# A change to a kernel

A Trainium2 kernel in raw Bass. Each change is traced through the code before it is run; then its result is given, and at the end why.

## The inputs

From the reference program:

~~~python
kernel_name = 'mk_seq_preln_d2_jaxref_r8_3d6d4e'
~~~

The reference program's inputs, by name, type and shape:

~~~text
L0_attn_x: float32 [1, 2048, 128]
L0_attn_w_qkv: float32 [384, 128]
L0_attn_w_proj: float32 [128, 128]
L0_attn_q_norm_w: float32 [8]
L0_attn_k_norm_w: float32 [8]
L0_ffn_w_freq_real: float32 [128, 128]
L0_ffn_w_freq_imag: float32 [128, 128]
L0_ffn_bias: float32 [128]
L1_attn_Wq: float32 [128, 128]
L1_attn_bq: float32 [128]
L1_attn_Wk: float32 [128, 128]
L1_attn_bk: float32 [128]
L1_attn_Wv: float32 [128, 128]
L1_attn_bv: float32 [128]
L1_attn_Wo: float32 [128, 128]
L1_attn_bo: float32 [128]
L1_attn_stdp: float32 [16]
L1_ffn_Wq: float32 [128, 2560]
L1_ffn_Wkv: float32 [128, 5120]
L1_ffn_Ws: float32 [128, 40]
L1_ffn_Wd: float32 [128, 40]
L1_ffn_Wo: float32 [64, 640]
~~~

## The kernel

This version passes the check below. Parts that the changes do not touch are left out, as marked.

~~~python
from contextlib import ExitStack
import numpy as np
import concourse.bass as bass
from concourse import mybir
F32 = mybir.dt.float32
F32R = mybir.dt.float32r
BF16 = mybir.dt.bfloat16
ALU = mybir.AluOpType
ACT = mybir.ActivationFunctionType
AX = mybir.AxisListType
P = 128
T = 2048
NT = T // P
D = 128
CH = 512
NC = T // CH
TPC = CH // P
H0, D0 = 16, 8
GH = 4
NG = H0 // GH
H1, E1, D1 = 8, 5, 64
TOP = 3
LN_EPS = 1e-5
RMS_EPS = 1e-6
NEG = -1e30
NP0, NP1 = 6, 5
NS = 2
M1 = NT // 2
U1 = NC * M1
ACC = 6
RING = (4, 5, 7)
MAX0 = (-1.5, 6.0, 21.0, 44.0)
PROJ1 = (2.05, 20.5)
STAGE1 = (2.2, 3.0, 3.7)
SHARE = 704
MAX1 = 1.6
def preparation0():
    out, late = [], None
    for g in range(NG):
# ... lines 40 to 46 left out
        for c in range(NC):
            if c + 1 < NC:
                out.append((("q", g, c + 1), 1))
            if c + 2 < NC:
                out.append((("k", g, c + 2), 1))
            items = []
            for i in range(TPC):
                for b in range(c + 1):
                    n = min(GH, TPC // (i + 1)) if b == c else 1
                    items += [(("max", g, c, i, b, h, n), 1) for h in range(0, GH, n)]
            if late:
                items.insert(5, (late, 1))
            out += items + [(("m", g, c), 0.5)]
            late = ("q2", g, c)
    return out + [(late, 1)]
def preparation1():
    out = []
    for h in range(H1):
        u = U1 * h
        out.append((u - U1 - 4, ("w", h)))
        start, step = u - U1 + PROJ1[0], (PROJ1[1] - PROJ1[0]) / NT
        for n in range(NT):
            if h == 0 and n == 0:
                out.append((start, ("gates",)))
            out += [(start + step * (n + j / 3), ("proj", h, n, j)) for j in range(3)]
        for c in range(NC):
            end = start + step * TPC * (c + 1)
            out += [(end + STAGE1[0], ("hi", h, c)), (end + STAGE1[1], ("lo", h, c))]
            out += [(end + STAGE1[2] + 0.3 * w, ("t", h, c, w)) for w in range(3)]
        for c in range(NC):
            end = u + M1 * c - MAX1
            start = end - M1 if c > 1 else u - MAX1 + 0.4 if c else u - U1 + PROJ1[1] + STAGE1[2] + 0.9
            items = [("max", h, TPC * c + i, b) for i in range(TPC) for b in range(NC)]
            out += [(start + (end - start) * k / len(items), item) for k, item in enumerate(items)]
            out += [(end, ("m", h, c)), (end + 1, ("q2", h, c))]
    return sorted(out, key=lambda p: p[0])
def paced(preparation, units):
    places = {("q2", 0, c): MAX0[c] for c in range(NC)}
    places |= {("q2", g, NC - 1): units * g + MAX0[-1] for g in range(1, NG)}
    at, knots, costs = 0.0, [(0.0, -30.0)], []
    for step, cost in preparation:
        if step in places:
            knots.append((at, places[step]))
        costs.append(at)
        at += cost
    return [(float(np.interp(a, *zip(*knots))), step) for a, (step, _) in zip(costs, preparation)]
def merge(preparation, units, foreground):
    seq, i = [], 0
    for u in range(2 * units):
        while i < len(preparation) and preparation[i][0] < u / 2:
            seq.append(preparation[i][1])
            i += 1
        seq += foreground(u // 2, u % 2)
    assert i == len(preparation)
    return seq
class Ring:
    def __init__(self, seq, by_dve, by_act):
        self.turn, self.read, self.by_act, self.order = {}, {}, by_act, []
        counts = {True: 0, False: 0}
        for step in seq:
            if step[0] in by_dve + by_act:
                a = step[0] in by_act
                counts[a] += 1
                self.turn[step], self.read[step] = len(self.order), counts[a]
                self.order.append(step)
    def bank(self, step):
        return RING[self.turn[step] % len(RING)]
def build(nc, A):
    ctx = ExitStack()
    with ctx:
        def sem(name):
            return ctx.enter_context(nc.semaphore(name))
        def sbuf(stack, name, shape, dt=F32):
            return stack.enter_context(nc.sbuf_tensor(name, shape, dt))
        ps = ctx.enter_context(nc.psum_tensor("ps", [P, 8, CH], F32))
# ... lines 122 to 128 left out
        power = sbuf(ctx, "power", [P, TPC])
# ... lines 130 to 139 left out
        bd = sbuf(ctx, "bd", [P, 2, D])
        bsum = sbuf(ctx, "bsum", [P, H0])
        lden = sbuf(ctx, "lden", [P, 2, TPC, H0])
        l0 = ExitStack()
        s0 = lambda name, shape, dt=F32: sbuf(l0, name, shape, dt)
        identb = s0("identb", [P, P], BF16)
        masksb = s0("masksb", [P, 2, P], BF16)
        wqkv = s0("wqkv", [P, 3 * D])
        wproj = s0("wproj", [P, D])
        normw = s0("normw", [P, 2, D0])
        rope = s0("rope", [P, NT, 2, D0 // 2])
        mix = s0("mix", [P, P])
        bias0 = s0("bias0", [P, D])
        ms = s0("ms", [P, NT, 2 * H0])
        mxp = s0("mxp", [P, TPC, GH, NC])
# ... lines 155 to 159 left out
        qT = s0("qT", [P, 2, T], F32R)
        early = ExitStack()
        se = lambda name, shape, dt=F32: sbuf(early, name, shape, dt)
        masks = se("masks", [P, 2, P])
# ... lines 164 to 172 left out
        lt = sbuf(linear, "lt", [P, 2, 2, CH])
# ... lines 174 to 176 left out
        qkv = s0("qkv", [P, NT, 3 * D])
        linear = ExitStack()
        qfT = sbuf(linear, "qfT", [P, T])
        kf = sbuf(linear, "kf", [P, NT, D])
        vf = sbuf(linear, "vf", [P, NT, D + 2])
        linear.close()
        kM0 = s0("kM0", [P, GH, T], F32R)
        rotating = ExitStack()
        tmp = sbuf(rotating, "tmp", [P, NT, 2 * H0, D0])
        rotating.close()
        kM1 = s0("kM1", [P, GH, T], F32R)
        kM = (kM0, kM1)
        l0.close()
        l1 = ExitStack()
        s1 = lambda name, shape, dt=F32: sbuf(l1, name, shape, dt)
        z = s1("z", [P, NT, E1, D1])
        xh = s1("xh", [P, T], F32R)
        xl = s1("xl", [P, T], F32R)
# ... lines 195 to 234 left out
        s_pconst = sem("s_pconst")
# ... lines 236 to 251 left out
        s_turn0 = sem("s_turn0")
        s_read0d = sem("s_read0d")
        s_read0a = sem("s_read0a")
        s_turn1 = sem("s_turn1")
        s_read1d = sem("s_read1d")
        s_read1a = sem("s_read1a")
        s_m = sem("s_m")
        s_sc = sem("s_sc")
        s_exp = sem("s_exp")
        s_av = sem("s_av")
        s_oT = sem("s_oT")
        s_pj = sem("s_pj")
        s_res = sem("s_res")
# ... lines 265 to 308 left out
        def foreground1(u, half):
            if half == 0:
                return [("S", u)] if u < U1 * H1 else []
            seq = []
            if 0 <= u - 2 < U1 * H1:
                seq += [("V", u - 2), ("D", u - 2)]
                if (u - 1) % M1 == 0:
                    seq.append(("O", (u - 1) // M1 - 1))
            if 0 <= u - 4 < U1 * H1 and (u - 3) % M1 == 0:
                seq.append(("F", (u - 3) // M1 - 1))
            return seq
# ... lines 320 to 334 left out
        SEQ0 = merge(by_place(paced(preparation0(), 2 * N0) + after0), 2 * N0 * NG + 36, foreground0)
        NORM = {step: i for i, step in enumerate(
            [s for s in SEQ0 if s[0] in ("sd", "sd2")] + [("sd3", c) for c in range(NC)])}
        assert [s for s in SEQ0 if s[0] in ("pj", "mix")] == [
            ({"sd": "pj", "sd2": "mix"}[s[0]], s[1]) for s in NORM if s[0] != "sd3"]
        SEQ1 = merge(by_place(preparation1() + after1), U1 * H1 + 16, foreground1)
        ring0 = Ring(SEQ0, ("max", "F", "pj", "mix", "lin"), ("k", "q", "q2", "at", "lt", "lt2"))
        ring1 = Ring(SEQ1, ("proj", "max", "F", "y"), ("t", "q2", "zt"))
        def wait_read(eng, ring, step):
            a, d = (s_read0a, s_read0d) if ring is ring0 else (s_read1a, s_read1d)
            eng.wait_ge(a if step[0] in ring.by_act else d, ring.read[step])
        def wait_turn(eng, ring, step):
            eng.wait_ge(s_turn0 if ring is ring0 else s_turn1, ring.turn[step] + 1)
        def diag(c, jt):
            return max(0, P * (jt - TPC * c))
        def wait_experts(eng, m):
            if m < NT and m % 2:
                eng.wait_ge(s_gaddv, (m + 1) // 2)
            else:
                eng.wait_ge(s_gadd, m // 2 + 1 if m < NT else m - NT // 2 + 1)
        PAIRS = {r: slice((r - 1) * (2 * E1 - r) // 2, r * (2 * E1 - r - 1) // 2) for r in range(1, E1)}
        def ranks(eng, order_after, a):
# ... lines 357 to 369 left out
        def heads(i, hs):
            n = hs.stop - hs.start
            hh = slice(H0 * i + hs.start, H0 * i + hs.stop)
            a = qkv[:, :, 0:2 * D].rearrange("p n (h d) -> p n h d", d=D0)[:, :, hh, :]
            w = normw[:, i, :].unsqueeze(1).unsqueeze(1).to_broadcast([P, NT, n, D0])
            cos, sin = (rope[:, :, r, :].unsqueeze(2).to_broadcast([P, NT, n, D0 // 2]) for r in range(2))
            return a, ms[:, :, hh], tmp[:, :, hh, :], w, cos, sin
        def norm_and_rotate(eng, order_after, hs):
            half = D0 // 2
            parts = [heads(i, hs) for i in range(2)]
            for a, m, t, w, cos, sin in parts:
                ins = eng.tensor_tensor(a, a, m.unsqueeze(3).to_broadcast(list(a.shape)), ALU.mult)
            order_after(ins)
            for a, m, t, w, cos, sin in parts:
                ins = eng.tensor_tensor(a, a, w, ALU.mult)
            order_after(ins)
            for a, m, t, w, cos, sin in parts:
                eng.tensor_tensor(t[:, :, :, 0:half], a[:, :, :, 0:half], sin, ALU.mult)
                ins = eng.tensor_tensor(t[:, :, :, half:D0], a[:, :, :, half:D0], sin, ALU.mult)
            order_after(ins)
            for a, m, t, w, cos, sin in parts:
                eng.tensor_tensor(a[:, :, :, 0:half], a[:, :, :, 0:half], cos, ALU.mult)
                ins = eng.tensor_tensor(a[:, :, :, half:D0], a[:, :, :, half:D0], cos, ALU.mult)
            order_after(ins)
            for a, m, t, w, cos, sin in parts:
                eng.tensor_tensor(a[:, :, :, 0:half], a[:, :, :, 0:half], t[:, :, :, half:D0], ALU.subtract)
                ins = eng.tensor_tensor(a[:, :, :, half:D0], a[:, :, :, half:D0], t[:, :, :, 0:half], ALU.add)
            return ins
# ... lines 398 to 440 left out
        def _(pe):
            def transpose_tiles(src, ready, count):
                for c in range(NC):
                    pe.wait_ge(ready, count(c))
                    for i in range(TPC):
                        n = TPC * c + i
                        mm = pe.transpose(ps[:, c, P * i:P * (i + 1)], src[:, n, :], ident[:])
                    mm.then_inc(s_tp, 1)
            pe.wait_ge(s_load, 16 * 12)
            transpose_tiles(xn, s_xn, lambda c: c + 1)
            for n in range(NT):
# ... lines 452 to 454 left out
                pe.matmul(ps[:, 4 + n % 4, 0:3 * D], xnT[:, P * n:P * (n + 1)], wqkv[:],
                          start=True, stop=True).then_inc(s_qkv, 1)
            pe.wait_ge(s_qkvev, NT)
            pe.wait_ge(s_const, 1)
            pe.matmul(ps[:, 0, 0:P], wfreq[:, 0, :], dft[:, 0, :], start=True, stop=False)
            pe.matmul(ps[:, 0, 0:P], wfreq[:, 1, :], dft[:, 1, :], start=False, stop=True)
            pe.matmul(ps[:, 1, 0:P], wfreq[:, 1, :], dft[:, 0, :], start=True, stop=False)
            pe.matmul(ps[:, 1, 0:P], wfreq[:, 0, :], ndft[:], start=False, stop=True).then_inc(s_mixw, 1)
            pe.wait_ge(s_mixc, 1)
            pe.matmul(ps[:, 2, 0:P], ab[:, 0, :], dft[:, 0, :], start=True, stop=False)
            pe.matmul(ps[:, 2, 0:P], ab[:, 1, :], ndft[:], start=False, stop=True).then_inc(s_mixw, 1)
            pe.wait_ge(s_mixc, 2)
            def take(ring, step):
                turn = ring.turn[step]
                if turn >= len(RING):
                    wait_read(pe, ring, ring.order[turn - len(RING)])
                return ring.bank(step)
            def chunk_transposes(ring, step, src, rows=P):
                b = take(ring, step)
                for i in range(TPC):
                    mm = pe.transpose(ps[0:rows, b, P * i:P * (i + 1)], src(i), ident[:])
                return mm
            for step in SEQ0:
                kind = step[0]
                if kind == "k":
                    _, g, c = step
                    pe.wait_ge(s_stagek, g + 1)
                    chunk_transposes(ring0, step, lambda i: stagek[:, TPC * c + i, :, :].rearrange(
                        "p h r -> p (h r)")).then_inc(s_turn0, 1)
                elif kind in ("q", "q2"):
                    _, g, c = step
                    pe.wait_ge(s_stageq, g + 1)
                    if kind == "q2":
                        pe.wait_ge(s_m, NC * g + c + 1)
                    chunk_transposes(ring0, step, lambda i: stageq[:, TPC * c + i, :, :].rearrange(
                        "p h r -> p (h r)")).then_inc(s_turn0, 1)
                elif kind == "max":
                    _, g, c, i, b, h, n = step
                    bank = take(ring0, step)
                    wait_read(pe, ring0, ("q", g, c))
                    wait_read(pe, ring0, ("k", g, b))
                    w = P * (i + 1) if b == c else CH
                    for a in range(n):
                        it = TPC * c + i
                        mm = pe.matmul(ps[:, bank, w * a:w * (a + 1)], qT[:, g % 2, P * it:P * (it + 1)],
                                       kM[g % 2][:, h + a, CH * b:CH * b + w], start=True, stop=b < c)
                        if b == c:
                            mm = pe.matmul(ps[:, bank, w * (a + 1) - P:w * (a + 1)], identb[:], masksb[:, 0, :],
                                           start=False, stop=True)
                    mm.then_inc(s_turn0, 1)
                elif kind == "S":
                    u = step[1]
                    g, (c, jt) = u // (2 * N0), STEPS0[u // 2 % N0]
                    off = diag(c, jt)
                    if u >= NS:
                        pe.wait_ge(s_exp, u - NS + 1)
                    wait_read(pe, ring0, ("q2", g, c))
                    wait_read(pe, ring0, ("k", g, c))
                    for i in range(2):
                        h = 2 * (u % 2) + i
                        b = 2 * (u % NS) + i
                        mm = pe.matmul(ps[:, b, off:CH], kM[g % 2][:, h, P * jt:P * (jt + 1)],
                                       qT[:, g % 2, CH * c + off:CH * (c + 1)], start=True, stop=jt < TPC * c)
                        if jt >= TPC * c:
                            mm = pe.matmul(ps[:, b, off:off + P], identb[:], masksb[:, 1, :], start=False, stop=True)
                    mm.then_inc(s_sc, 1)
                elif kind == "V":
                    k = step[1]
                    g, (c, jt) = k // N0, STEPS0[k % N0]
                    off = diag(c, jt)
                    pe.wait_ge(s_stagev, g + 1)
                    pe.wait_ge(s_exp, 2 * k + 2)
                    if jt == 0 and g * NC + c:
                        pe.wait_ge(s_oT, g * NC + c)
# ... lines 529 to 534 left out
                elif kind == "F":
# ... lines 536 to 538 left out
                    chunk_transposes(ring0, step,
                                     lambda i: oT[:, m % 2, P * i:P * (i + 1)]).then_inc(s_turn0, 1)
                elif kind in ("at", "lt", "lt2"):
                    c = step[1]
                    if kind == "at":
                        wait_read(pe, ring0, ("F", NG - 1, c))
                    else:
                        pe.wait_ge(s_xn, NC + NORM["sd" if kind == "lt" else "sd2", c] + 1)
                    chunk_transposes(ring0, step, lambda i: xn[:, TPC * c + i, :]).then_inc(s_turn0, 1)
                elif kind == "lin":
                    i = step[1]
                    b = take(ring0, step)
                    wait_read(pe, ring0, ("lt2", i // 3))
                    pe.wait_ge(s_load1, 16 * 16)
                    if i % 3 == 0:
# ... lines 554 to 576 left out
            def numerators(c):
                if c >= 1:
                    pe.wait_ge(s_lden, c)
                for i in range(TPC):
                    n = TPC * c + i
                    pe.matmul(ps[:, c, P * i:P * (i + 1)], qfT[:, P * n:P * (n + 1)], bd[:, 0, :],
                              start=True, stop=True)
                    mm = pe.matmul(ps[:, 5, H0 * i:H0 * (i + 1)], qfT[:, P * n:P * (n + 1)], bsum[:],
                                   start=True, stop=True)
                mm.then_inc(s_lin, 1)
# ... lines 587 to 599 left out
            def transposes3(c):
                pe.wait_ge(s_xn, NC + NORM["sd3", c] + 1)
                for i in range(TPC):
                    mm = pe.transpose(ps[:, c, P * i:P * (i + 1)], xn[:, TPC * c + i, :], ident[:])
                mm.then_inc(s_tp, 1)
            def logits(c):
                pe.wait_ge(s_xnT, NC + c + 1)
                for i in range(TPC):
                    n = TPC * c + i
                    mm = pe.matmul(ps[:, 4 + c, 80 * i:80 * (i + 1)], xnT[:, P * n:P * (n + 1)],
                                   wgate[:, :, :].rearrange("p a f -> p (a f)"), start=True, stop=True)
                mm.then_inc(s_g1, 1)
# ... lines 612 to 708 left out
        def _(act):
# ... lines 710 to 712 left out
            for c in range(NC):
                act.wait_ge(s_tp, c + 1)
                nc.scalar.activation(xnT[:, CH * c:CH * (c + 1)], ps[:, c, :], ACT.Copy).then_inc(s_xnT, 1)
            for n in range(NT):
                act.wait_ge(s_qkv, n + 1)
                nc.scalar.activation(qkv[:, n, :], ps[:, 4 + n % 4, 0:3 * D], ACT.Copy).then_inc(s_qkvev, 1)
            act.wait_ge(s_ms, 1)
            nc.scalar.activation(msg[:, :, :, 0:GH], msg[:, :, :, 0:GH], ACT.Sqrt, bias=eps[:, 1:2],
                                 scale=1.0 / D0).then_inc(s_rms, 1)
            act.wait_ge(s_mixw, 1)
            nc.scalar.activation(ab[:], ps[:, 0:2, 0:P], ACT.Copy).then_inc(s_mixc, 1)
            act.wait_ge(s_mixw, 2)
            nc.scalar.activation(mix[:], ps[:, 2, 0:P], ACT.Copy, scale=1.0 / D).then_inc(s_mixc, 1)
            act.wait_ge(s_load1, 16 * 16)
            nc.scalar.activation(stdp[:, 1, :], stdp[:, 0, :], ACT.Exp, scale=-1.0).then_inc(s_lina, 1)
            act.wait_ge(s_pconst, 1)
            for step in SEQ0:
                kind = step[0]
                if kind in ("k", "q", "q2"):
                    _, g, c = step
                    wait_turn(act, ring0, step)
                    if g >= 2:
                        act.wait_ge(s_sc, 2 * N0 * (g - 1))
                    b = ring0.bank(step)
                    if kind == "k":
                        if g == 1:
                            act.wait_ge(s_pconst, 2)
                        for h in range(GH):
                            rows = slice(32 * h, 32 * h + 32)
                            ins = nc.scalar.activation(kM[g % 2][rows, h, CH * c:CH * (c + 1)], ps[rows, b, :],
                                                       ACT.Copy)
                        ins.then_inc(s_read0a, 1)
                    else:
                        nc.scalar.activation(qT[:, g % 2, CH * c:CH * (c + 1)], ps[:, b, :],
                                             ACT.Copy).then_inc(s_read0a, 1)
                elif kind == "S":
                    u = step[1]
                    off = diag(*STEPS0[u // 2 % N0])
                    act.wait_ge(s_sc, u + 1)
                    if u >= NP0:
                        act.wait_ge(s_av, (u - NP0) // 2 + 1)
                    b = 2 * (u % NS)
                    nc.scalar.activation(pbuf0[:, u % NP0, :, off:CH], ps[:, b:b + 2, off:CH], ACT.Exp,
                                         scale=float(D0) ** -0.5).then_inc(s_exp, 1)
                elif kind == "O":
                    _, g, c = step
                    m = g * NC + c
                    act.wait_ge(s_av, N0 * g + LAST0[c])
                    if m >= 2:
                        wait_turn(act, ring0, ("F", (m - 2) // NC, (m - 2) % NC))
                    nc.scalar.activation(oT[:, m % 2, :], ps[:, ACC, :], ACT.Copy).then_inc(s_oT, 1)
                elif step == ("rest", 0):
                    act.wait_ge(s_ms, 2)
                    nc.scalar.activation(msg[:, :, :, GH:], msg[:, :, :, GH:], ACT.Sqrt, bias=eps[:, 1:2],
                                         scale=1.0 / D0).then_inc(s_rms, 1)
                elif kind in ("at", "lt", "lt2"):
                    c = step[1]
                    wait_turn(act, ring0, step)
                    nc.scalar.activation(xnT[:, CH * c:CH * (c + 1)], ps[:, ring0.bank(step), :],
                                         ACT.Copy).then_inc(s_read0a, 1)
                elif kind == "ex":
                    i = step[1]
                    if i % 3 == 0:
                        wait_read(act, ring0, ("lin", i))
                    else:
                        act.wait_ge(s_lq, i - i // 3)
                    w = 2 * D if i % 3 else CH
                    nc.scalar.activation(lt[:, i % 2, 0, 0:w], lt[:, i % 2, 0, 0:w], ACT.Exp).then_inc(s_lina, 1)
            def tokens(c):
                act.wait_ge(s_tp, NC + c + 1)
                q = slice(CH * c, CH * (c + 1))
                nc.scalar.activation(xh[:, q], ps[:, c, :], ACT.Copy)
                nc.scalar.activation(xnT[:, q], ps[:, c, :], ACT.Copy).then_inc(s_xnT, 1)
            for c in range(NC + 1):
                if c < NC:
                    act.wait_ge(s_at, c + 1)
                    nc.scalar.activation(aT[:, CH * c:CH * (c + 1)], ps[:, c, :], ACT.Copy).then_inc(s_aT, 1)
                if c >= 3:
                    tokens(c - 3)
# ... lines 792 to 799 left out
            for step in SEQ1:
# ... lines 801 to 844 left out
                elif kind == "zt":
# ... lines 846 to 850 left out
                    nc.scalar.activation(zT[:, n % 2, 0:2, :].rearrange("p a t -> p (a t)"), ps[:, b, 0:2 * P],
                                         ACT.Copy)
                    nc.scalar.activation(zT[0:64, n % 2, 2, :], ps[0:64, b, 2 * P:3 * P], ACT.Copy).then_inc(s_read1a, 1)
        @block.vector
        def _(dve):
            v = nc.vector
            order = [0]
            def link(ins):
                order[0] += 1
                ins.then_inc(s_dve, 1)
                dve.wait_ge(s_dve, order[0])
            def statistics(first, count):
                for n in range(first, first + count):
                    ins = v.bn_stats(stats[:, n, :], x[:, n, :])
                link(ins)
                for n in range(first, first + count):
                    ins = v.bn_aggr(meanvar[:, n, :], stats[:, n, :])
                ins.then_inc(s_mv, 1)
            def norm(first, count):
                for n in range(first, first + count):
                    ins = v.tensor_scalar(xn[:, n, :], x[:, n, :], meanvar[:, n, 0:1], rstd[:, n:n + 1],
                                          ALU.subtract, ALU.mult)
                    if n % TPC == TPC - 1:
                        ins.then_inc(s_xn, 1)
# ... lines 875 to 877 left out
            dve.wait_ge(s_load, 16 * 12)
            statistics(0, NT)
            dve.wait_ge(s_std, 1)
            link(v.reciprocal(rstd[:], std[:]))
            norm(0, NT)
            v.tensor_copy(identb[:], ident[:])
            v.tensor_copy(masksb[:], masks[:])
            v.tensor_scalar(ndft[:], dft[:, 1, :], -1.0, None, ALU.mult).then_inc(s_const, 1)
            dve.wait_ge(s_qkvev, NT)
            def squares(hs):
                for i in range(2):
                    a, _, t, _, _, _ = heads(i, hs)
                    ins = v.tensor_tensor(t, a, a, ALU.mult)
                link(ins)
                for i in range(2):
                    _, m, t, _, _, _ = heads(i, hs)
                    ins = v.tensor_reduce(m, t, AX.X, ALU.add)
                ins.then_inc(s_ms, 1)
# ... lines 896 to 901 left out
            link(norm_and_rotate(v, link, first))
            dve.wait_ge(s_pconst, 1)
            for step in SEQ0:
                kind = step[0]
# ... lines 906 to 923 left out
                elif kind == "stageq":
                    g = step[1]
                    if g:
                        wait_turn(dve, ring0, ("q2", g - 1, NC - 1))
                    gq = qkv[:, :, 32 * g:32 * (g + 1)].rearrange("p n (h d) -> p n h d", d=D0)
                    v.tensor_copy(stageq[:, :, :, 2 * D0:3 * D0].bitcast(F32R), gq)
                    v.tensor_copy(stageq[:, :, :, 0:D0].bitcast(F32R), gq)
                    link(v.memset(stageq[:, :, :, 24:25], 0.0))
                    v.tensor_tensor(stageq[:, :, :, D0:2 * D0], gq, stageq[:, :, :, 0:D0],
                                    ALU.subtract).then_inc(s_stageq, 1)
                elif kind == "max":
                    _, g, c, i, b, h, n = step
                    wait_turn(dve, ring0, step)
                    w = P * (i + 1) if b == c else CH
                    v.tensor_reduce(mxp[:, i, h:h + n, b],
                                    ps[:, ring0.bank(step), 0:w * n].rearrange("p (h k) -> p h k", h=n),
                                    AX.X, ALU.max).then_inc(s_read0d, 1)
                    last = step
                elif kind == "m":
                    _, g, c = step
                    wait_read(dve, ring0, last)
                    if g or c:
                        dve.wait_ge(s_m, NC * g + c)
                    link(v.tensor_reduce(mx[:], mxp[:, :, :, 0:c + 1], AX.X, ALU.max))
                    v.tensor_scalar(stageq[:, TPC * c:TPC * (c + 1), :, 24:25].bitcast(F32R), mx[:].unsqueeze(3),
                                    -1.0, None, ALU.mult).then_inc(s_m, 1)
                elif kind == "F":
                    _, g, c = step
                    wait_turn(dve, ring0, step)
                    if g or c:
                        wait_read(dve, ring0, ("F", g, c - 1) if c else ("F", g - 1, NC - 1))
                    o = ps[:, ring0.bank(step), :].rearrange("p (n h r) -> p n h r", n=TPC, h=GH)
                    link(v.reciprocal(rden[:].unsqueeze(3), o[:, :, :, D0:D0 + 1]))
                    dst = xn[:, TPC * c:TPC * (c + 1), 32 * g:32 * (g + 1)].rearrange("p n (h d) -> p n h d", d=D0)
                    v.tensor_tensor(dst, o[:, :, :, 0:D0], rden[:].unsqueeze(3).to_broadcast([P, TPC, GH, D0]),
                                    ALU.mult).then_inc(s_read0d, 1)
                elif kind in ("pj", "mix"):
                    c = step[1]
                    xc = x[:, TPC * c:TPC * (c + 1), :]
                    wait_turn(dve, ring0, step)
                    v.tensor_tensor(xc, ps[:, ring0.bank(step), :].rearrange("p (n d) -> p n d", n=TPC), xc,
                                    ALU.add).then_inc(s_read0d, 1)
                    wait_read(dve, ring0, step)
                    if kind == "mix":
# ... lines 968 to 971 left out
                elif kind in ("ln", "ln2"):
                    c = step[1]
                    wait_read(dve, ring0, ("at" if kind == "ln" else "lt", c))
                    dve.wait_ge(s_rstd, NORM["sd" + kind[2:], c] + 1)
                    norm(TPC * c, TPC)
# ... lines 977 to 1026 left out
            def quotients(c):
                dve.wait_ge(s_lin, 2 + c)
                ld = lden[:, c % 2]
                v.tensor_scalar(ld, ps[:, 5, 0:TPC * H0].rearrange("p (n h) -> p n h", n=TPC), 1e-6, None,
                                ALU.add).then_inc(s_lden, 1)
                dve.wait_ge(s_lden, c + 1)
                link(v.reciprocal(ld, ld))
                v.tensor_tensor(a_n[:, TPC * c:TPC * (c + 1), :].rearrange("p n (h d) -> p n h d", d=D0),
                                ps[:, c, :].rearrange("p (n h d) -> p n h d", n=TPC, h=H0),
                                ld.unsqueeze(3).to_broadcast([P, TPC, H0, D0]), ALU.mult).then_inc(s_lind, 1)
            def residual(c):
                dve.wait_ge(s_pj, c + 1)
                xc = x[:, TPC * c:TPC * (c + 1), :]
                ins = v.tensor_tensor(xc, ps[:, 6 + c % 2, :].rearrange("p (n d) -> p n d", n=TPC), xc, ALU.add)
                ins.then_inc(s_res, 1)
                dve.wait_ge(s_res, NC + c + 1)
                link(v.tensor_tensor(xc, xc, blin[:, 2, :].unsqueeze(1).to_broadcast([P, TPC, D]), ALU.add))
                statistics(TPC * c, TPC)
# ... lines 1045 to 1152 left out
        def _(pool):
            g_ = nc.gpsimd
            order = [0]
            def link(ins):
                order[0] += 1
                ins.then_inc(s_pool, 1)
                pool.wait_ge(s_pool, order[0])
            g_.memset(stageq[:, :, :, 24:32], 0.0)
            g_.memset(stagek[:, :, :, 24:25], 1.0)
            g_.memset(stagek[:, :, :, 25:32], 0.0)
            g_.memset(stagev[:, :, :, :, D0:D0 + 1].rearrange("p b n h r -> p (b n h) r"), 1.0)
            g_.memset(stagev[:, :, :, :, D0 + 1:32].rearrange("p b n h r -> p (b n h) r"), 0.0)
            g_.memset(power[:], -0.5)
            g_.memset(kM0[:].bitcast(F32), 0.0).then_inc(s_pconst, 1)
            pool.wait_ge(s_pconst, 1)
            pool.wait_ge(s_qkvev, NT)
            def deviation(step):
                tiles = slice(TPC * step[1], TPC * (step[1] + 1))
                pool.wait_ge(s_mv, 2 + NORM[step])
                link(g_.tensor_scalar(rstd[:, tiles], meanvar[:, tiles, 1], LN_EPS, None, ALU.add))
                g_.tensor_tensor(rstd[:, tiles], rstd[:, tiles], power[:], ALU.pow).then_inc(s_rstd, 1)
            for step in SEQ0:
                if step == ("rest", 1):
                    pool.wait_ge(s_ms, 3)
                    norm_and_rotate(g_, link, rest).then_inc(s_roped, 1)
                    pool.wait_ge(s_roped, 1)
                    g_.memset(kM1[:].bitcast(F32), 0.0).then_inc(s_pconst, 1)
                    pool.wait_ge(s_pconst, 2)
                elif step[0] == "stagek":
                    g = step[1]
                    if g >= 2:
                        pool.wait_ge(s_av, N0 * (g - 1))
                    gv = qkv[:, :, 2 * D + 32 * g:2 * D + 32 * (g + 1)].rearrange("p n (h d) -> p n h d", d=D0)
                    g_.tensor_copy(stagev[:, g % 2, :, :, 0:D0], gv).then_inc(s_stagev, 1)
                    pool.wait_ge(s_stagev, g + 1)
                elif step[0] in ("sd", "sd2"):
                    deviation(step)
            for c in range(NC):
                deviation(("sd3", c))
            for c in range(NC):
                pool.wait_ge(s_xnT, NC + c + 1)
                q = slice(CH * c, CH * (c + 1))
                g_.tensor_tensor(xl[:, q], xnT[:, q], xh[:, q].bitcast(F32), ALU.subtract).then_inc(s_xl, 1)
            pool.wait_ge(s_xl, NC)
            pool.wait_ge(s_g2, NC)
            pool.wait_ge(s_sig, 1)
            ranks(g_, link, 0).then_inc(s_rank, 1)
            link(g_.memset(z[:], 0.0))
            for step in SEQ1:
                if step[0] == "proj" and step[3] == 2:
                    _, h, n, _j = step
                    m = NT * h + n
                    if m < NT and m % 2:
                        continue
                    wait_read(pool, ring1, step)
                    if h and n == 0:
                        pool.wait_ge(s_st1, NC * h)
                    if h >= 2 and n == 0:
                        pool.wait_ge(s_av1, U1 * (h - 1))
                    t = gt[:, m % 2]
                    link(g_.tensor_tensor(gs[:], t[:, :, 0:2, :], t[:, :, 2:4, :], ALU.add))
# ... lines 1214 to 1245 left out
_INPUTS = {
# ... lines 1247 to 1251 left out
_TRANSPOSED = {"wqkvT": "L0_attn_w_qkv", "wprojT": "L0_attn_w_proj", "lWq": "L1_attn_Wq", "lWk": "L1_attn_Wk",
# ... lines 1253 to 1267 left out
def kernel(**inputs):
# ... lines 1269 to 1277 left out
    aps = {k: nc.dram_tensor(f"in_{k}", a.shape, mybir.dt.from_np(a.dtype), kind="ExternalInput").ap()
           for k, a in arrays.items()}
    aps["out"] = nc.dram_tensor("out_0", (T, D), F32, kind="ExternalOutput").ap()
# ... lines 1281 to 1284 left out
~~~

## The check

Each version is built for the chip and then run in the instruction-level simulator with its race detector on. The run must end, and the outputs must be finite and agree with the reference within bounds. A version can fail by a data race, a semaphore race, a deadlock, NaN or inf, wrong values, a read of memory that it has not written, or a refusal by the build. The simulator fills memory that was never written with NaN and refuses most reads of bytes that still belong to an earlier tile. The race detector takes semaphore waits and drains, with what follows from them, as order. Queue order serves between TensorE's matmuls and transposes, except in the row-tile case below; on another engine it does not order a compute instruction's write after an earlier compute instruction's read, whatever the distance. It also counts as data races, when nothing orders them, two engines on one PSUM bank and 32-partition quadrant, reads included; two matmuls from different row tiles of one tiling mode into one bank and quadrant; and two Pool instructions in which different Q7 cores both read or both write the same 16 partitions, the cores being counted from each operand's start partition. A wait on an engine's compute instruction covers its earlier compute instructions. Most reads of SBUF or PSUM bytes last written under another tensor's name are refused, padding included.

## Change 1, to the kernel above

~~~diff
--- before.py
+++ after.py
@@ -28,7 +28,10 @@
 M1 = NT // 2
 U1 = NC * M1
 ACC = 6
-RING = (4, 5, 7)
+SIDE0 = (7,)
+RING1 = (4, 5, 7)
+PAIRS0 = 3
+SEGMENTS = {1: ((0, 0), (1, P)), 2: ((2, 0),), 3: ((3, 0),)}
 MAX0 = (-1.5, 6.0, 21.0, 44.0)
 PROJ1 = (2.05, 20.5)
 STAGE1 = (2.2, 3.0, 3.7)
@@ -50,10 +53,9 @@
             if c + 2 < NC:
                 out.append((("k", g, c + 2), 1))
             items = []
-            for i in range(TPC):
-                for b in range(c + 1):
-                    n = min(GH, TPC // (i + 1)) if b == c else 1
-                    items += [(("max", g, c, i, b, h, n), 1) for h in range(0, GH, n)]
+            for b in range(c + 1):
+                for i in range(b == c, TPC):
+                    items += [(("max", g, c, hp, b, i), 1) for hp in range(GH // 2)]
             if late:
                 items.insert(5, (late, 1))
             out += items + [(("m", g, c), 0.5)]
@@ -100,8 +102,8 @@
     assert i == len(preparation)
     return seq
 class Ring:
-    def __init__(self, seq, by_dve, by_act):
-        self.turn, self.read, self.by_act, self.order = {}, {}, by_act, []
+    def __init__(self, seq, by_dve, by_act, banks):
+        self.turn, self.read, self.by_act, self.order, self.banks = {}, {}, by_act, [], banks
         counts = {True: 0, False: 0}
         for step in seq:
             if step[0] in by_dve + by_act:
@@ -110,7 +112,14 @@
                 self.turn[step], self.read[step] = len(self.order), counts[a]
                 self.order.append(step)
     def bank(self, step):
-        return RING[self.turn[step] % len(RING)]
+        return self.banks[self.turn[step] % len(self.banks)]
+class Pairs:
+    def __init__(self, seq):
+        self.order = [s for s in seq if s[0] in ("S", "max")]
+        self.turn = {s: i for i, s in enumerate(self.order)}
+        self.maxes = {s: i for i, s in enumerate(s for s in self.order if s[0] == "max")}
+    def bank(self, step):
+        return 2 * (self.turn[step] % PAIRS0)
 def build(nc, A):
     ctx = ExitStack()
     with ctx:
@@ -143,7 +152,7 @@
         l0 = ExitStack()
         s0 = lambda name, shape, dt=F32: sbuf(l0, name, shape, dt)
         identb = s0("identb", [P, P], BF16)
-        masksb = s0("masksb", [P, 2, P], BF16)
+        masksb = s0("masksb", [P, 3, P], BF16)
         wqkv = s0("wqkv", [P, 3 * D])
         wproj = s0("wproj", [P, D])
         normw = s0("normw", [P, 2, D0])
@@ -180,12 +189,11 @@
         kf = sbuf(linear, "kf", [P, NT, D])
         vf = sbuf(linear, "vf", [P, NT, D + 2])
         linear.close()
-        kM0 = s0("kM0", [P, GH, T], F32R)
-        rotating = ExitStack()
-        tmp = sbuf(rotating, "tmp", [P, NT, 2 * H0, D0])
-        rotating.close()
-        kM1 = s0("kM1", [P, GH, T], F32R)
-        kM = (kM0, kM1)
+        kT0 = s0("kT0", [P, T], F32R)
+        tmp = s0("tmp", [P, NT, 2 * H0, D0])
+        s0("apart", [P, 2 * NT])
+        kT1 = s0("kT1", [P, T], F32R)
+        kT = (kT0, kT1)
         l0.close()
         l1 = ExitStack()
         s1 = lambda name, shape, dt=F32: sbuf(l1, name, shape, dt)
@@ -255,6 +263,8 @@
         s_turn1 = sem("s_turn1")
         s_read1d = sem("s_read1d")
         s_read1a = sem("s_read1a")
+        s_pair0 = sem("s_pair0")
+        s_max0 = sem("s_max0")
         s_m = sem("s_m")
         s_sc = sem("s_sc")
         s_exp = sem("s_exp")
@@ -338,8 +348,9 @@
         assert [s for s in SEQ0 if s[0] in ("pj", "mix")] == [
             ({"sd": "pj", "sd2": "mix"}[s[0]], s[1]) for s in NORM if s[0] != "sd3"]
         SEQ1 = merge(by_place(preparation1() + after1), U1 * H1 + 16, foreground1)
-        ring0 = Ring(SEQ0, ("max", "F", "pj", "mix", "lin"), ("k", "q", "q2", "at", "lt", "lt2"))
-        ring1 = Ring(SEQ1, ("proj", "max", "F", "y"), ("t", "q2", "zt"))
+        ring0 = Ring(SEQ0, ("F", "pj", "mix", "lin"), ("k", "q", "q2", "at", "lt", "lt2"), SIDE0)
+        pairs0 = Pairs(SEQ0)
+        ring1 = Ring(SEQ1, ("proj", "max", "F", "y"), ("t", "q2", "zt"), RING1)
         def wait_read(eng, ring, step):
             a, d = (s_read0a, s_read0d) if ring is ring0 else (s_read1a, s_read1d)
             eng.wait_ge(a if step[0] in ring.by_act else d, ring.read[step])
@@ -466,9 +477,18 @@
             pe.wait_ge(s_mixc, 2)
             def take(ring, step):
                 turn = ring.turn[step]
-                if turn >= len(RING):
-                    wait_read(pe, ring, ring.order[turn - len(RING)])
+                if turn >= len(ring.banks):
+                    wait_read(pe, ring, ring.order[turn - len(ring.banks)])
                 return ring.bank(step)
+            def take_pair(step):
+                turn = pairs0.turn[step]
+                if turn >= PAIRS0:
+                    before = pairs0.order[turn - PAIRS0]
+                    if before[0] == "S":
+                        pe.wait_ge(s_exp, before[1] + 1)
+                    else:
+                        pe.wait_ge(s_max0, pairs0.maxes[before] + 1)
+                return pairs0.bank(step)
             def chunk_transposes(ring, step, src, rows=P):
                 b = take(ring, step)
                 for i in range(TPC):
@@ -489,34 +509,40 @@
                     chunk_transposes(ring0, step, lambda i: stageq[:, TPC * c + i, :, :].rearrange(
                         "p h r -> p (h r)")).then_inc(s_turn0, 1)
                 elif kind == "max":
-                    _, g, c, i, b, h, n = step
-                    bank = take(ring0, step)
+                    _, g, c, hp, b, i = step
+                    bank = take_pair(step)
                     wait_read(pe, ring0, ("q", g, c))
                     wait_read(pe, ring0, ("k", g, b))
-                    w = P * (i + 1) if b == c else CH
-                    for a in range(n):
-                        it = TPC * c + i
-                        mm = pe.matmul(ps[:, bank, w * a:w * (a + 1)], qT[:, g % 2, P * it:P * (it + 1)],
-                                       kM[g % 2][:, h + a, CH * b:CH * b + w], start=True, stop=b < c)
-                        if b == c:
-                            mm = pe.matmul(ps[:, bank, w * (a + 1) - P:w * (a + 1)], identb[:], masksb[:, 0, :],
-                                           start=False, stop=True)
-                    mm.then_inc(s_turn0, 1)
+                    for t, at in SEGMENTS[i] if b == c else ((i, 0),):
+                        it = TPC * c + t
+                        w = P * (t + 1) if b == c else CH
+                        for a in range(2):
+                            rows = slice(32 * (2 * hp + a), 32 * (2 * hp + a) + 32)
+                            mm = pe.matmul(ps[:, bank + a, at:at + w], qT[rows, g % 2, P * it:P * (it + 1)],
+                                           kT[g % 2][rows, CH * b:CH * b + w], start=at == 0, stop=b < c,
+                                           tile_position=(rows.start, 0), skip_group_check=b == c)
+                    if b == c:
+                        for a in range(2):
+                            for t, at in SEGMENTS[i]:
+                                mm = pe.matmul(ps[:, bank + a, at + P * t:at + P * (t + 1)], identb[:],
+                                               masksb[:, 1, :], start=False, stop=True, skip_group_check=True)
+                    mm.then_inc(s_pair0, 1)
                 elif kind == "S":
                     u = step[1]
                     g, (c, jt) = u // (2 * N0), STEPS0[u // 2 % N0]
                     off = diag(c, jt)
-                    if u >= NS:
-                        pe.wait_ge(s_exp, u - NS + 1)
+                    bank = take_pair(step)
                     wait_read(pe, ring0, ("q2", g, c))
                     wait_read(pe, ring0, ("k", g, c))
                     for i in range(2):
-                        h = 2 * (u % 2) + i
-                        b = 2 * (u % NS) + i
-                        mm = pe.matmul(ps[:, b, off:CH], kM[g % 2][:, h, P * jt:P * (jt + 1)],
-                                       qT[:, g % 2, CH * c + off:CH * (c + 1)], start=True, stop=jt < TPC * c)
-                        if jt >= TPC * c:
-                            mm = pe.matmul(ps[:, b, off:off + P], identb[:], masksb[:, 1, :], start=False, stop=True)
+                        rows = slice(32 * (2 * (u % 2) + i), 32 * (2 * (u % 2) + i) + 32)
+                        mm = pe.matmul(ps[:, bank + i, off:CH], kT[g % 2][rows, P * jt:P * (jt + 1)],
+                                       qT[rows, g % 2, CH * c + off:CH * (c + 1)], start=True, stop=jt < TPC * c,
+                                       tile_position=(rows.start, 0))
+                    if jt >= TPC * c:
+                        for i in range(2):
+                            mm = pe.matmul(ps[:, bank + i, off:off + P], identb[:], masksb[:, 0, :],
+                                           start=False, stop=True)
                     mm.then_inc(s_sc, 1)
                 elif kind == "V":
                     k = step[1]
@@ -735,13 +761,8 @@
                         act.wait_ge(s_sc, 2 * N0 * (g - 1))
                     b = ring0.bank(step)
                     if kind == "k":
-                        if g == 1:
-                            act.wait_ge(s_pconst, 2)
-                        for h in range(GH):
-                            rows = slice(32 * h, 32 * h + 32)
-                            ins = nc.scalar.activation(kM[g % 2][rows, h, CH * c:CH * (c + 1)], ps[rows, b, :],
-                                                       ACT.Copy)
-                        ins.then_inc(s_read0a, 1)
+                        nc.scalar.activation(kT[g % 2][:, CH * c:CH * (c + 1)], ps[:, b, :],
+                                             ACT.Copy).then_inc(s_read0a, 1)
                     else:
                         nc.scalar.activation(qT[:, g % 2, CH * c:CH * (c + 1)], ps[:, b, :],
                                              ACT.Copy).then_inc(s_read0a, 1)
@@ -751,7 +772,7 @@
                     act.wait_ge(s_sc, u + 1)
                     if u >= NP0:
                         act.wait_ge(s_av, (u - NP0) // 2 + 1)
-                    b = 2 * (u % NS)
+                    b = pairs0.bank(step)
                     nc.scalar.activation(pbuf0[:, u % NP0, :, off:CH], ps[:, b:b + 2, off:CH], ACT.Exp,
                                          scale=float(D0) ** -0.5).then_inc(s_exp, 1)
                 elif kind == "O":
@@ -881,7 +902,8 @@
             link(v.reciprocal(rstd[:], std[:]))
             norm(0, NT)
             v.tensor_copy(identb[:], ident[:])
-            v.tensor_copy(masksb[:], masks[:])
+            v.tensor_copy(masksb[:, 0, :], masks[:, 1, :])
+            v.tensor_copy(masksb[:, 1, :], masks[:, 0, :])
             v.tensor_scalar(ndft[:], dft[:, 1, :], -1.0, None, ALU.mult).then_inc(s_const, 1)
             dve.wait_ge(s_qkvev, NT)
             def squares(hs):
@@ -932,16 +954,18 @@
                     v.tensor_tensor(stageq[:, :, :, D0:2 * D0], gq, stageq[:, :, :, 0:D0],
                                     ALU.subtract).then_inc(s_stageq, 1)
                 elif kind == "max":
-                    _, g, c, i, b, h, n = step
-                    wait_turn(dve, ring0, step)
-                    w = P * (i + 1) if b == c else CH
-                    v.tensor_reduce(mxp[:, i, h:h + n, b],
-                                    ps[:, ring0.bank(step), 0:w * n].rearrange("p (h k) -> p h k", h=n),
-                                    AX.X, ALU.max).then_inc(s_read0d, 1)
+                    _, g, c, hp, b, i = step
+                    dve.wait_ge(s_pair0, pairs0.maxes[step] + 1)
+                    bank = pairs0.bank(step)
+                    for t, at in SEGMENTS[i] if b == c else ((i, 0),):
+                        w = P * (t + 1) if b == c else CH
+                        ins = v.tensor_reduce(mxp[:, t, 2 * hp:2 * hp + 2, b], ps[:, bank:bank + 2, at:at + w],
+                                              AX.X, ALU.max)
+                    ins.then_inc(s_max0, 1)
                     last = step
                 elif kind == "m":
                     _, g, c = step
-                    wait_read(dve, ring0, last)
+                    dve.wait_ge(s_max0, pairs0.maxes[last] + 1)
                     if g or c:
                         dve.wait_ge(s_m, NC * g + c)
                     link(v.tensor_reduce(mx[:], mxp[:, :, :, 0:c + 1], AX.X, ALU.max))
@@ -1162,8 +1186,7 @@
             g_.memset(stagek[:, :, :, 25:32], 0.0)
             g_.memset(stagev[:, :, :, :, D0:D0 + 1].rearrange("p b n h r -> p (b n h) r"), 1.0)
             g_.memset(stagev[:, :, :, :, D0 + 1:32].rearrange("p b n h r -> p (b n h) r"), 0.0)
-            g_.memset(power[:], -0.5)
-            g_.memset(kM0[:].bitcast(F32), 0.0).then_inc(s_pconst, 1)
+            g_.memset(power[:], -0.5).then_inc(s_pconst, 1)
             pool.wait_ge(s_pconst, 1)
             pool.wait_ge(s_qkvev, NT)
             def deviation(step):
@@ -1176,8 +1199,6 @@
                     pool.wait_ge(s_ms, 3)
                     norm_and_rotate(g_, link, rest).then_inc(s_roped, 1)
                     pool.wait_ge(s_roped, 1)
-                    g_.memset(kM1[:].bitcast(F32), 0.0).then_inc(s_pconst, 1)
-                    pool.wait_ge(s_pconst, 2)
                 elif step[0] == "stagek":
                     g = step[1]
                     if g >= 2:
~~~

### Trace

1. Hunks in order.
 - Constants: `RING` becomes `SIDE0 = (7,)` and `RING1 = (4, 5, 7)`; `PAIRS0 = 3`; `SEGMENTS` packs the diagonal maxima.
 - `preparation0`: max steps become (g, c, hp, b, i).
 - `Ring` takes `banks`; new class `Pairs` hands out banks 0-1, 2-3, 4-5.
 - SBUF: `masksb` 2→3 planes; `kM0`/`kM1` (32 KiB each) become `kT0`/`kT1` (8 KiB each); `tmp` is no longer overlaid; `apart` is 128 bytes.
 - Semaphores `s_pair0` and `s_max0` are new; layer 0 max leaves `ring0`.
 - PE: `take_pair`; max and S become 32-row tiles with `tile_position`; masks swap planes.
 - ACT: one k copy; exp takes its bank from `pairs0`.
 - DVE: two mask copies; max reduces over two banks; `m` waits on `s_max0`.
 - Pool: both kM memsets and the `s_pconst` 2 increment and wait are gone.

2. Coverage of `mxp`. For c=0, `range(b == c, TPC)` gives i=1,2,3 with hp 0,1: 6 steps. i=1 carries t=0 at columns 0..127 and t=1 at 128..383; i=2 fills 0..383; i=3 fills 0..511. For c=3: b=0..2 give 4·2 steps each and b=3 gives 6, so 30. Every (t, head pair, b≤c) is written before `m` reads `mxp[:, :, :, 0:c + 1]`. Input `[P,2,w]` reduces to `mxp[:, t, 2hp:2hp+2, b]`, `[P,2]`. The shapes agree.

3. Written-bits for i=1. Head a, t=0 has `start=at == 0` True and clears its bank. t=1 has start False, but columns 128..383 have clear bits, so it overwrites. Masks land at `at+P*t`: 0..127 for t=0, 256..383 for t=1, the last 128 columns of each segment; i=2 gives 256..383, i=3 gives 384..511. Their bits are set, so they add. The Trainium skill's page on PSUM states that a matmul without first_mm overwrites clear columns and adds on set ones, which is what the packing needs.

4. Do different row tiles meet in one bank? Within a step head a writes only `bank + a`, and both segments of one head use the same row tile. The mask matmul has K=128, a different tiling mode, issued after both heads, so the rule about row tiles of one mode does not apply. A later user with other rows goes through `take_pair`: at turn 3 it waits for turn 0's reader, `s_exp` ≥ u+1 or `s_max0` ≥ index+1. That reader had waited on `s_sc` or `s_pair0`, posted by the last matmul of its step. The bank is empty of TensorE work and of readers when rewritten.

5. Is one increment on the last matmul enough when a=0 and a=1 run concurrently? The Trainium skill's TensorE page says matmuls complete in program order, even packed, and a wait covers earlier instructions. It also lists K=32 tiles at (32i, 0) as supported. Operands `kT[rows]` and `qT[rows]` start at partitions 0/32/64/96, equal to `rows.start`; the output starts at 0.

6. First use of banks 0..5: turns 0..2 do not wait. PE already passed `s_qkvev` ≥ 16 and `s_mixc` ≥ 2; ACT did all earlier PSUM evacuations, so banks 0..7 are drained. Exp reads `b:b+2` of its own pair, ACC is 6, ring0 is 7: no shared bank.

7. Values: with kM, other heads' rows were zero in a K=128 contraction. Now K=32 takes just the head's own rows (8+8+8+1, rest zeros or one). `stageq` 24 is 0 before `m`, then -max, against `stagek` 24 equal to 1. Same sums. Masks: plane 0 holds `masks[:,1]` and S uses plane 0; plane 1 holds `masks[:,0]` and max uses plane 1. The swap is consistent. Plane 2 is never read.

8. Removed waits. `act.wait_ge(s_pconst, 2)` protected rows from the memset of kM1, and that memset is gone. `s_pconst` 1 now sits on the `power` memset, covering the earlier Pool memsets; ACT and DVE still wait for 1. The single k copy writes all 128 rows of kT, so nothing needs prefilling. `u >= NS` on `s_exp` is replaced by `take_pair`.

9. WAR on kT and qT. For g≥2 ACT waits `s_sc` ≥ 2·N0·(g-1): S of group g-2 finished; max of g-2 precedes on PE. q2 overwrites qT's chunk after PE waits `s_m`, which DVE posts after the last `s_max0`. Covered.

10. Overlay. After qkv the linear tensors take 8192 + 8192 + 16·130·4 = 24704 bytes. New: kT0 8192, tmp 16384, apart 128 = 24704. So kT1 begins exactly past `vf`, and S of group 3 may still read kT1 while lin steps fill qfT/kf/vf. kT0's last S is group 2's, before any F of group 3 that lin depends on. tmp is done at `s_roped`, long before kf. The remaining growth is 256 bytes in masksb against about 32 KiB saved. Offsets of l1 tensors do not move; their loads are left out, so nothing is claimed there.

11. Does the sequence contain a wait on a later step? q2's place against S: with 82 + H cost between pins 80 apart (H hidden in preparation0), q2(g,0) falls near fraction (H+15.5)/(H+82). With H=5 that is 80g-17, before S at 80g; q2(g,1) is near 80g-2, needed by 80g+8; q2(g,2) near 80g+20, needed by 80g+24. It holds for any H below about 24. For g=0 the places are pinned at -1.5, 6, 21, 44 against 0, 8, 24, 48 (chunk-ordered steps presumed; foreground0 is left out). `items.insert(5, late)` needs more than 5 items for its old effect: 14 at c=1.

12. Single-slot bank 7: each `take` waits for the previous ring step's reader, ACT or DVE, which walk the same SEQ0 order. Exp waits `s_av` for V (u-6)//2, earlier in order. Every new wait points backwards, so no cycle. k for g=2 is placed near 80+44, after the S of group 0 that its `s_sc` wait needs.

13. DVE neighbours: consecutive reduces write disjoint `mxp` entries; `m` waits the last one, and its reduce is linked before later maxes overwrite mxp. After SEQ0, banks 0..5 are reused by numerators; PE by then has waited on later ACT and DVE reads. `s_max0`, `s_pair0` each have one incrementing engine.

14. Weighing: no failing place found. The riskiest new access is the row-tiled pair of banks reused by other row tiles, closed by `pe.wait_ge(s_max0, pairs0.maxes[before] + 1)` and its `s_exp` twin; next is kT1 beside vf, closed by `apart`. Remaining doubt sits in left-out lines and the builder's view of f32r row tiles. A pass is expected.

Verdict before the run: it passes the check (chance of passing: 80 in 100).

### Result

The version passed the check. It also gave the right result on a Trainium2 chip.

## Why change 1 passed

A near version read memory that it had not written, or went out of bounds:

~~~text
RuntimeError: Attempt to read data for sbuf tensor kT (id: 58) accessed memory that's potentially conflicting with
  - kf (line 129, 
~~~

From that version to this one:

~~~diff
--- before.py
+++ after.py
@@ -190,6 +190,9 @@
         vf = sbuf(linear, "vf", [P, NT, D + 2])
         linear.close()
-        kT = s0("kT", [P, 2, T], F32R)
+        kT0 = s0("kT0", [P, T], F32R)
         tmp = s0("tmp", [P, NT, 2 * H0, D0])
+        s0("apart", [P, 2 * NT])
+        kT1 = s0("kT1", [P, T], F32R)
+        kT = (kT0, kT1)
         l0.close()
         l1 = ExitStack()
@@ -517,5 +520,5 @@
                             rows = slice(32 * (2 * hp + a), 32 * (2 * hp + a) + 32)
                             mm = pe.matmul(ps[:, bank + a, at:at + w], qT[rows, g % 2, P * it:P * (it + 1)],
-                                           kT[rows, g % 2, CH * b:CH * b + w], start=at == 0, stop=b < c,
+                                           kT[g % 2][rows, CH * b:CH * b + w], start=at == 0, stop=b < c,
                                            tile_position=(rows.start, 0), skip_group_check=b == c)
                     if b == c:
@@ -534,5 +537,5 @@
                     for i in range(2):
                         rows = slice(32 * (2 * (u % 2) + i), 32 * (2 * (u % 2) + i) + 32)
-                        mm = pe.matmul(ps[:, bank + i, off:CH], kT[rows, g % 2, P * jt:P * (jt + 1)],
+                        mm = pe.matmul(ps[:, bank + i, off:CH], kT[g % 2][rows, P * jt:P * (jt + 1)],
                                        qT[rows, g % 2, CH * c + off:CH * (c + 1)], start=True, stop=jt < TPC * c,
                                        tile_position=(rows.start, 0))
@@ -759,5 +762,5 @@
                     b = ring0.bank(step)
                     if kind == "k":
-                        nc.scalar.activation(kT[:, g % 2, CH * c:CH * (c + 1)], ps[:, b, :],
+                        nc.scalar.activation(kT[g % 2][:, CH * c:CH * (c + 1)], ps[:, b, :],
                                              ACT.Copy).then_inc(s_read0a, 1)
                     else:
~~~

The place most easily broken is the storage shared with the layer-1 linear tensors. Both overlays start after `qkv`: `qfT` takes 8192 bytes, `kf` 8192 and `vf` 16·130·4 = 8320, so they end at 24704.

In the near version, `kT` of `[P, 2, T]` starts at the same place, so its plane 1 covers bytes 8192 to 16383, exactly those of `kf`. Group 3 uses `g % 2` = 1. Linear work on an early chunk can start once that chunk's `F` of group 3 is done, while later chunks of group 3 still read `kT`. The message names `kT` as the tensor read and `kf` as the conflicting one. The reader is likely a group 3 `S` or `max` matmul; the message does not name the instruction.

The passing version puts `kT0` at 0 to 8191, `tmp` at 8192 to 24575 and `apart` at 24576 to 24703, so `kT1` starts at 24704, past `vf`. Of these, only `kT0`, last used by group 2, `tmp`, finished with the rotation, and the spacer `apart`, which no printed line reads or writes, share bytes with the linear tensors.

The deciding rule is the check's: most reads of bytes last written under another tensor's name are refused. The sizes come from the code.

The trace in hindsight. The forecast was right. Step 10 decided it: it added both overlays to 24704 bytes and saw that group 3 may still read `kT1` while the linear tensors fill. Step 14 ranked this second, behind the row-tiled banks, but named `apart` as the closing line.

Step 11's "(H+15.5)/(H+82)" does not follow from the printed lines, which, unless a left-out line resets `late`, insert the late `q2` after five maxima of the next group's first chunk. Unless a left-out line resets `late`, the fraction is 9.5/(H+83) for groups 1 and 2, and 9.5/76 for group 3. `q2` then falls earlier, so the conclusion stands. The step also rests on the left-out `foreground0` and a guessed H.

Two small slips change nothing. Step 1's "`tmp` is no longer overlaid" holds for the second key buffer only, since the linear tensors now share its bytes, as step 10 uses. Step 13 has `numerators` reuse banks 0..5, but the printed lines write banks 0 to 3 and 5.

The pass settles the doubt about the builder accepting f32r row tiles.

To carry over. When a change splits, shrinks or moves a tensor in storage that a later phase reuses, add up both overlays in bytes and check, for each buffer half, that its last reader finishes before the new owner's first write.
